# A change to a kernel

A Trainium2 kernel in raw Bass. Each change is traced through the code before it is run; then its result is given, and at the end why.

## The inputs

From the reference program:

~~~python
kernel_name = 'mk_seq_preln_d1_jaxref_r4_5c19c4'
~~~

The reference program's inputs, by name, type and shape:

~~~text
L0_attn_x: float32 [16, 512, 512]
L0_attn_Wq: float32 [256, 512]
L0_attn_Wk: float32 [256, 512]
L0_attn_Wv: float32 [512, 512]
L0_attn_Wog: float32 [512, 512]
L0_attn_Wig: float32 [8, 512]
L0_attn_big: float32 [8]
L0_attn_Wfg: float32 [8, 512]
L0_attn_bfg: float32 [8]
L0_attn_gamma: float32 [8, 64]
L0_attn_Wout: float32 [512, 512]
L0_ffn_w1: float32 [2048, 512]
L0_ffn_b1: float32 [2048]
L0_ffn_w2: float32 [512, 2048]
L0_ffn_b2: float32 [512]
~~~

## The kernel

This version passes the check below. Parts that the changes do not touch are left out, as marked.

~~~python
from contextlib import ExitStack
import concourse.bass as bass
from concourse import mybir
F32 = mybir.dt.float32
F16 = mybir.dt.float16
I32 = mybir.dt.int32
# ... lines 7 to 14 stand in the diff
LN_EPS = 1e-5
MASKED = -30000.0
X_SCALE = 2.0 ** 11
H_SCALE = 2.0 ** 12
TOP = 2.0 ** 15
TINY = 2.0 ** -100
HI, LO = 0, 1
def at(b, per, k):
    return b * per + k
class Chain:
    def __init__(self, b, per):
        self.b, self.per, self.n = b, per, 0
    def next(self):
        self.n += 1
        assert self.n <= self.per, self.n
# ... lines 30 to 32 left out
def block_program(nc, x, Wq, Wk, Wv, Wog, Wig, big, Wfg, bfg, gamma, Wout, w1, b1, w2, b2, out):
    B, S, D = x.shape
    QK, DV_ALL = Wq.shape[0], Wv.shape[0]
    NH, DHV = gamma.shape
    DQ = QK // NH
    FF = w1.shape[0]
    T = S // P
    KD = D // P
    NF = FF // P
    HG = NH * DQ // P
    H4 = NH // HG
    VA = DHV + 1
# ... lines 45 to 47 left out
    STACK = 2 * 32 + NH
    UNITS = FF * D // (P * D)
# ... lines 50 to 52 left out
    W_GATE, W_V, W_QK, W_O, W_OUT, W_GELU, GAMMA = range(7)
    EARLY, LATER = slice(W_GATE, W_QK), slice(W_QK, GAMMA)
    assert (T, KD, HG, QK, DV_ALL) == (4, 4, 2, 256, D)
# ... lines 56 to 61 left out
    U_T2 = -KD
# ... lines 63 to 67 left out
    with ExitStack() as ctx:
# ... lines 69 to 72 left out
        def sem(name):
            return ctx.enter_context(nc.semaphore(name))
        wT = sb("wT", [P, 2, KD, 4 * D], F16)
        wgT = sb("wgT", [P, KD, 2, P // 2], F16)
        w1T = sb("w1T", [P, KD, FF], F16)
# ... lines 78 to 81 left out
        ident = sb("ident", [P, P])
# ... lines 83 to 87 left out
        peak = sb("peak", [P, 7])
        bound = sb("bound", [P, 7])
# ... lines 90 to 92 left out
        gcol = sb("gcol", [P, KD])
        split_scale = sb("split_scale", [P, 2])
        evac = sb("evac", [P, 6])
        asum1, asum2 = sb("asum1", [P, UNITS // 2]), sb("asum2", [P, KD])
        w12 = sb("w12", [P, 4, 2])
# ... lines 98 to 100 left out
        xT = sb("xT", [P, 2, T, KD, P], F16)
        hoT = sb("hoT", [P, T, 2, KD, P], F16)
        x2T = sb("x2T", [P, 2, T, KD, P], F16)
        qT = sb("qT", [P, HG, S])
        kT = sb("kT", [P, HG, S])
        qw = sb("qw", [P, HG, LATE])
        fcol = sb("fcol", [P, HG, T - 1])
        vaug = sb("vaug", [P, T, NH, VA])
        sig = sb("sig", [P, T, D])
        dec = sb("dec", [P, NH, S])
        ktok = sb("ktok", [P, T - 1, QK])
        cst = sb("cst", [P, T - 1, HG, H4 * VA])
        g32 = sb("g32", [P, 2, S])
        gT = sb("gT", [P, 2, NF, S], F16)
        stack = sb("stack", [STACK, S])
        gtok = sb("gtok", [P, T, 3, NH])
# ... lines 117 to 123 stand in the diff
        cent = [kT[:, i, :] for i in range(2)]
        head_parts = [qT[:, i, :].bitcast(F16).rearrange("p (a d) -> p a d", a=2) for i in range(2)]
        square = ktok[:, 0:2, :]
        ahead_stats = g32[:, 0, 0:6 * T].rearrange("p (t n) -> p t n", n=6)
        k_halves, q_halves = (hoT[:, :, :, :, :].rearrange("p t a k c -> p (t a k c)")
                              .rearrange("p (u a g s) -> p u a g s", u=2, a=2, g=HG)[:, u, :, :, :] for u in range(2))
# ... lines 130 to 135 stand in the diff
        s_w2early = [sem(f"s_w2early{n}") for n in range(4)]
        s_const = sem("s_const")
        s_ident = sem("s_ident")
        s_pchain = sem("s_pchain")
# ... lines 140 to 145 stand in the diff
        s_scales = sem("s_scales")
        s_whi = sem("s_whi")
        s_wfill = sem("s_wfill")
        s_wfree = [sem(f"s_wfree{n}") for n in range(4)]
        s_abs = sem("s_abs")
        s_asum = sem("s_asum")
        s_allsum = sem("s_allsum")
        s_thr = sem("s_thr")
        s_low = [sem("s_low_pool"), sem("s_low_dve")]
        s_tern = sem("s_tern")
        s_ufill = sem("s_ufill")
        s_sign = sem("s_sign")
        s_low2, s_tern2 = sem("s_low2"), sem("s_tern2")
        s_ufill2 = sem("s_ufill2")
# ... lines 160 to 197 left out
        def pa_index(b, use):
            if isinstance(b, int) and b == 0:
                return KD + use + 2 * sum(use >= pair for pair in X_PAIRS)
            return at(b, PA_USES, 2 * KD + use)
        def pa_filled(b, use):
            return pa_index(b, use) + 1
        def pa_taken(b, use):
            if isinstance(b, int) and b == 0:
                return pa_index(b, use) // 2
            return at(b, PA_USES // 2, KD + use // 2)
        def pa_done(b, use):
            return pa_taken(b, use) + 1
        def x_index(b, k):
            return k if b == 0 else KD + X_PAIRS[k // 2] + k
# ... lines 212 to 216 left out
        def pf_index(fb, use):
            return use + (KD if isinstance(fb, int) and fb == B - 1 else 0)
# ... lines 219 to 224 left out
        def tok(t):
            return slice(t * P, (t + 1) * P)
        HALVES = (slice(0, T // 2), slice(T // 2, T))
        RES_TILES = (slice(0, T // 2), slice(T // 2, T - 1), slice(T - 1, T))
# ... lines 229 to 232 left out
        def heads(j):
            return ph[:, :, 0:H4 * VA].rearrange("p a (h v) -> p a h v", v=VA)[:, :, :, 0:DHV]
        def by_head(ap):
            return ap.rearrange("p (a h v) -> p a h v", a=HG, h=H4)
        wbank = [ps[:, 0, :], ps[:, 1, :], pf[:, 0, :], pf[:, 1, :]]
# ... lines 238 to 240 left out
        def weight_use(n):
            return (None, None) if n == USE_GATE else divmod(n - (n > USE_GATE), KD)
# ... lines 243 to 253 left out
        def pair_bank(q):
            return pf[:, q % 2, :].bitcast(F16).rearrange("p (u k c) -> p u k c", u=2, c=P)
# ... lines 256 to 260 left out
        def _(sp):
# ... lines 262 to 313 left out
                             parts2.rearrange("p a t d -> p (a t d)"), transpose=True).then_inc(x2T_loaded, 16)
            def transpose_x(b):
                sp.wait_ge(part1_ok, at(b, 1, -1))
                load_x(b + 1)
                sp.wait_ge(pa_fill, pa_filled(b - 1, U_O + KD - 1))
                residual(b - 1, RES_TILES[1])
                sp.dma_start(xT[:, :, :, :, :].rearrange("p a t k c -> p (a t k) c"),
                             parts1.rearrange("p a t d -> p (a t d)"), transpose=True).then_inc(xT_loaded, 16)
            def store(fb, t, wait=True):
                if wait:
                    result_ready(fb, t)
                sp.dma_start(out[fb, tok(t), :], x1b[:, t, :]).then_inc(out_stored[t], 16)
            def result_ready(fb, t):
                use = U_F2 + t
# ... lines 328 to 334 stand in the diff
                        result_ready(fb, j)
                    sp.wait_ge(ho_lo[j], at(b, 1, 1))
                    if j == T - 1:
                        residual(b, RES_TILES[2])
                    elif fb is not None:
                        store(fb, j, wait=False)
                    sp.dma_start(hoT[:, j, :, :, :].rearrange("p a k c -> p (a k) c"),
                                 head_parts[j % 2].rearrange("p a d -> p (a d)"),
                                 transpose=True).then_inc(hoT_loaded[j], 16)
                if fb is not None:
                    store(fb, T - 1)
            sp.wait_ge(pa_fill, x_index(0, KD - 1) + 1)
            load_x(1)
            gate_rows(0)
# ... lines 349 to 354 left out
            heads_out(0, None, lambda: sp.wait_ge(pa_fill, x_index(1, KD - 1) + 1), lambda: load_x(2))
# ... lines 356 to 362 left out
            residual(B - 1, RES_TILES[1])
            heads_out(B - 1, B - 2)
            for t in range(T):
                store(B - 1, t)
            for t in range(T):
                sp.wait_ge(out_stored[t], 16 * B)
        @block.gpsimd
        def _(pool):
            nc.gpsimd.memset(gate_bias[:, :], 0.0)
            nc.gpsimd.memset(peak[:, :], 0.0)
            nc.gpsimd.memset(th, 0.0).then_inc(s_const, 1)
            nc.gpsimd.memset(wgT[:, :, :, :], 0.0)
            nc.gpsimd.memset(ident[:, :], 0.0)
            nc.gpsimd.memset(causal[:, :], 0.0)
# ... lines 377 to 382 stand in the diff
            nc.gpsimd.affine_select(out=ident[:, :], in_=ident[:, :], compare_op=ALU.not_equal, fill=1.0,
                                    base=0, pattern=[[-1, P]], channel_multiplier=1)
            nc.gpsimd.affine_select(out=causal[:, :], in_=causal[:, :], compare_op=ALU.is_ge, fill=MASKED,
                                    base=0, pattern=[[1, P]], channel_multiplier=-1)
            nc.gpsimd.affine_select(out=own_head[:, :], in_=own_head[:, :], compare_op=ALU.is_ge, fill=0.0,
                                    base=0, pattern=[[-DQ, H4]], channel_multiplier=1).then_inc(s_pchain, 1)
            pool.wait_ge(s_pchain, 2)
# ... lines 390 to 398 stand in the diff
            def ternary_low():
                for u in range(0, UNITS, 2):
                    if u == 0:
                        pool.wait_ge(s_thr, 1)
                    if u >= 4:
                        pool.wait_ge(s_tern, u - 3)
                    nc.gpsimd.tensor_scalar(low(u), rows[:, u, :], nthr[:, 0:1], None, ALU.is_le).then_inc(s_low[0], 1)
            def decay(b):
                for n in range(NH // 2):
                    if n % 2 == 0:
                        pool.wait_ge(r_loaded[n // 2], at(b, 16, 16))
                    rows_of = dec[:, 2 * n:2 * n + 2, :].rearrange("p h (t s) -> p (h t) s", s=P)
                    nc.gpsimd.tensor_tensor(rows_of, rows_of,
                                            causal[:, :].unsqueeze(1).to_broadcast([P, 2 * T, P]),
                                            ALU.add).then_inc(masked, 1)
# ... lines 414 to 421 left out
                pool.wait_ge(pool_a, at(b, POOL_A, j + 1))
                hc = by_head(cent[j % 2])
                nc.gpsimd.tensor_tensor(hc, hc, per_head(hinv[:, :], DHV), ALU.mult).then_inc(hn_ok, 1)
            def gated_lo(b, j):
                pool.wait_ge(ho_hi, at(b, T, j + 1))
                nc.gpsimd.tensor_tensor(head_parts[j % 2][:, LO, :], cent[j % 2], head_parts[j % 2][:, HI, :],
                                        ALU.subtract).then_inc(ho_lo[j], 1)
            def residual_bias(b, t):
                use = U_Y + t
                pool.wait_ge(pa_free[use % 2], pa_done(b, use))
                if not (isinstance(b, int) and b == 0):
                    pool.wait_ge(out_stored[t], at(b, 16, 0))
                nc.gpsimd.tensor_tensor(x1b[:, t, :], xres[:, t, :], b2r[:, :], ALU.add).then_inc(x1b_ok, 1)
            def layer_norm2(b):
# ... lines 436 to 460 stand in the diff
                for j in range(1, T):
                    gated_lo(b, j - 1)
                    head_norm(b, j)
                gated_lo(b, T - 1)
                for t in range(T):
                    if t == 1 and b + 2 < B:
                        layer_norm(b + 2)
                    residual_bias(b, t)
                layer_norm2(b)
            sequence(0, True)
            for b in range(1, B - 1):
                sequence(b, True)
            sequence(B - 1, False)
        @block.scalar
        def _(act):
            def sum_squares(g):
                if g == G_V:
                    act.wait_ge(s_const, 1)
                elif g is None:
                    act.wait_ge(s_sums, 1)
                else:
                    act.wait_ge(s_sums, 2)
                if g is None:
                    act.wait_ge(s_wload[4], 32)
                    nc.scalar.activation(sig[0:GROWS, 0, :], th, ACT.Square,
                                         accum_out=peak[0:GROWS, W_GATE:W_GATE + 1]).then_inc(s_sums, 1)
                else:
                    act.wait_ge(s_wload[g], 32 if g == G_QK else 16)
                    nc.scalar.activation(sig[:, :, :], group_rows(g), ACT.Square,
                                         accum_out=peak[:, W_V + g:W_V + g + 1]).then_inc(s_sums, 1)
            def weights_hi(*uses):
                for n in uses:
# ... lines 493 to 496 left out
                    if g is None:
                        nc.scalar.activation(wgT[:, :, HI, 0:GROWS], wbank[w_bank(n)][:, 0:KD * GROWS].rearrange("p (k r) -> p k r", r=GROWS),
# ... lines 499 to 503 left out
            def replace_rows(g):
                act.wait_ge(s_wfill, (USES_V, USES_QK, USES_O)[g][-1] + 1)
                if g == G_O:
                    act.wait_ge(s_peak, 1)
                load_w1(act, g)
            sums = Chain(0, 4 + UNITS // 2)
            def absolute_sums2(*quarters):
                for n in quarters:
                    act.wait_ge(s_w2early[n], 16)
                    nc.scalar.activation(early_w2(n), early_w2(n), ACT.Abs, accum_out=asum2[:, n:n + 1]).then_inc(s_abs, 1)
                    sums.next()
            def absolute_sums1(*pairs):
                for n in pairs:
                    act.wait_ge(s_w12[0][n // 2], 16)
                    act.wait_ge(s_abs, sums.n)
# ... lines 519 to 521 left out
                    sums.next()
# ... lines 523 to 527 left out
            def signs(*pairs):
                for q in pairs:
# ... lines 530 to 534 left out
                    nc.scalar.activation(tern(2 * q), rows[:, 2 * q, :], ACT.Sign, bias=nthr[:, 1:2])
                    nc.scalar.activation(low(2 * q), rows[:, 2 * q, :], ACT.Sign, bias=thr[:, 1:2]).then_inc(s_sign, 1)
            def ternary2_out(*pairs):
                for q in pairs:
                    act.wait_ge(s_ufill2, q + 1)
                    for u in (2 * q, 2 * q + 1):
                        nc.scalar.activation(w2T[:, 4 * (u % 4):4 * (u % 4) + 4, tok(u // 4)],
                                             pf[:, u % 2, :].rearrange("p (k c) -> p k c", c=P),
# ... lines 543 to 554 left out
            def gates(b, fb):
# ... lines 556 to 581 left out
                if fb is not None:
# ... lines 583 to 586 left out
                if fb is not None:
# ... lines 588 to 603 left out
            def gate_columns(b):
                act.wait_ge(ph_fill, at(b, PH_USES, U_GT + 1))
                nc.scalar.activation(gtok[:, :, :, :], ph[:, 0, :].rearrange("p (t a h) -> p t a h", t=T, h=32)[:, :, 0:3, 0:NH],
# ... lines 607 to 623 left out
            def decay(b, first):
                act.wait_ge(masked, at(b, NH // 2, first // 2 + 1))
                if first == 0:
                    act.wait_ge(ph_free, at(b, PH_USES, U_GT + 1))
                for h in (first, first + 1):
                    for j in range(T):
                        last = nc.scalar.activation(dec[:, h, tok(j)], dec[:, h, tok(j)], ACT.Exp,
                                                    bias=gtok[:, j, ROW_C, h:h + 1])
                    last.then_inc(d_ok, 1)
            def split2_hi(fb, ks):
                for k in ks:
                    act.wait_ge(pf_fill, pf_filled(fb, U_T2 + k))
                    nc.scalar.activation(x2T[:, HI, :, k, :], by_tile(pf[:, (U_T2 + k) % 2, :]), ACT.Copy,
                                         scale=X_SCALE).then_inc(x2t_hi, 1)
            def gelu(fb, f):
# ... lines 639 to 644 left out
                nc.scalar.activation(g32[:, f % 2, :], pf[:, use % 2, :], ACT.Gelu, bias=b1c[:, f:f + 1],
# ... lines 646 to 657 left out
            def sequence(b, fb, ahead):
                gates(b, fb)
                run_f = fb is not None
# ... lines 661 to 732 left out
            split_hi(0, range(KD))
# ... lines 734 to 741 left out
            split2_hi(B - 1, range(KD))
# ... lines 743 to 745 left out
        @block.vector
        def _(dve):
            ch_setup = Chain(0, 99)
            def setup_step(ins):
                ins.then_inc(s_dchain, 1)
                dve.wait_ge(s_dchain, ch_setup.next())
            def largest():
                dve.wait_ge(s_ident, 1)
                for g in (G_O, G_OUT):
                    dve.wait_ge(s_wload[g], 16)
                    nc.vector.tensor_reduce(peak[:, W_V + g:W_V + g + 1], group_rows(g), AX.XY, ALU.max,
                                            apply_absolute_value=True)
                dve.wait_ge(s_small, 48)
                nc.vector.tensor_reduce(peak[:, GAMMA:GAMMA + 1], gcol[:, :], AX.X, ALU.max, apply_absolute_value=True)
# ... lines 760 to 773 stand in the diff
                setup_step(nc.vector.tensor_scalar(bits, bits, 0x7F800000, None, ALU.bitwise_and))
                setup_step(nc.vector.tensor_scalar(wscale[:, cols], floor2[:, cols], TOP, None, ALU.mult))
                setup_step(nc.vector.reciprocal(winv[:, cols], wscale[:, cols]))
                if step == 1:
                    dve.wait_ge(s_bias, 32)
                    nc.vector.tensor_scalar(gate_bias[:, :], gate_bias[:, :], 1.0 / CAP, None, ALU.mult)
                    nc.vector.tensor_scalar(evac[:, W_V:W_V + 1], winv[:, W_V:W_V + 1], 1.0 / X_SCALE, None, ALU.mult)
                    nc.vector.tensor_scalar(evac[:, W_GATE:W_GATE + 1], winv[:, W_GATE:W_GATE + 1], 1.0 / (X_SCALE * CAP), None,
                                            ALU.mult).then_inc(s_scales, 1)
                else:
                    qk = winv[:, W_QK:W_QK + 1]
                    nc.vector.tensor_scalar(evac[:, W_QK:W_QK + 1], qk, 1.0 / X_SCALE, None, ALU.mult)
                    nc.vector.tensor_scalar(evac[:, W_GELU:W_GELU + 1], qk, DQ ** -0.5 / X_SCALE, None, ALU.mult)
                    nc.vector.tensor_scalar(evac[:, W_O:W_O + 1], winv[:, W_O:W_O + 1], 1.0 / X_SCALE, None, ALU.mult)
# ... lines 788 to 791 left out
                dve.wait_ge(s_scales, step)
            def weights_lo(*uses):
                for n in uses:
                    g, k = weight_use(n)
                    dve.wait_ge(s_whi, n + 1)
                    if g is None:
                        hi, lo = (wgT[:, :, part, 0:GROWS] for part in (HI, LO))
                        src = wbank[w_bank(n)][:, 0:KD * GROWS].rearrange("p (k r) -> p k r", r=GROWS)
# ... lines 800 to 805 left out
            def thresholds():
                dve.wait_ge(s_abs, 4 + UNITS // 2)
                nc.vector.tensor_reduce(asums[:, 0:1], asum1[:, :], AX.X, ALU.add)
                nc.vector.tensor_reduce(asums[:, 1:2], asum2[:, :], AX.X, ALU.add).then_inc(s_asum, 1)
                dve.wait_ge(s_allsum, 1)
                setup_step(nc.vector.tensor_scalar(thr, totals, 1.0 / (FF * D), 0.7, ALU.mult, ALU.mult))
                nc.vector.tensor_scalar(nthr, thr, -1.0, None, ALU.mult).then_inc(s_thr, 1)
                dve.wait_ge(s_thr, 1)
            def ternary(*units):
                for u in units:
                    by_pool = u % 2 == 0
                    if not by_pool:
                        if u >= 4:
                            dve.wait_ge(s_tern, u - 3)
                        nc.vector.tensor_scalar(low(u), rows[:, u, :], nthr[:, 0:1], None, ALU.is_le).then_inc(s_low[1], 1)
# ... lines 821 to 823 left out
                    nc.vector.scalar_tensor_tensor(tern(u), rows[:, u, :], thr[:, 0:1], low(u), ALU.is_ge,
                                                   ALU.subtract).then_inc(s_tern, 1)
            def ternary2(q):
# ... lines 827 to 832 left out
                nc.vector.tensor_scalar(low(u), rows[:, u, :], nthr[:, 1:2], None, ALU.is_le).then_inc(s_low2, 1)
                dve.wait_ge(s_low2, q + 1)
                nc.vector.scalar_tensor_tensor(tern(u), rows[:, u, :], thr[:, 1:2], low(u), ALU.is_ge,
                                               ALU.subtract).then_inc(s_tern2, 1)
            def mean_var(stats, order, ch):
                nc.vector.tensor_tensor(mean[:, :], stats[:, :, 1], stats[:, :, 4], ALU.add)
                nc.vector.tensor_tensor(dif[:, :], stats[:, :, 1], stats[:, :, 4], ALU.subtract)
                nc.vector.tensor_tensor(dev[:, :], stats[:, :, 2], stats[:, :, 5], ALU.add).then_inc(order, 1)
# ... lines 841 to 843 left out
                nc.vector.tensor_scalar(dev[:, :], dev[:, :], 1.0 / D, LN_EPS, ALU.mult, ALU.add).then_inc(order, 1)
                dve.wait_ge(order, ch.next())
            def norm_stats(b, *tiles):
                xstats = stats if b < 2 else ahead_stats
                for t in tiles:
# ... lines 849 to 851 left out
                    if t == T - 1:
# ... lines 853 to 856 left out
                        nc.vector.tensor_tensor(ve[:, :], dif[:, :], dev[:, :], ALU.add).then_inc(var1, 1)
            def norm_apply(b):
                dve.wait_ge(rstd1_ok, at(b, 1, 1))
                for t in range(T):
                    nc.vector.tensor_scalar(xin[:, t, :], xin[:, t, :], mean[:, t:t + 1], rstd[:, t:t + 1],
                                            ALU.subtract, ALU.mult).then_inc(xn_ok, 1)
            def split_lo(b, ks):
                for k in ks:
                    n = x_index(b, k)
                    dve.wait_ge(x_hi, b * KD + k + 1)
# ... lines 867 to 876 left out
            def gate_decay(b, ch, between):
                dve.wait_ge(gate_lo, at(b, 1, 1))
                nc.vector.tensor_tensor(th, pa[0:GROWS, U_GATE % 2, :], th, ALU.add).then_inc(pa_free[U_GATE % 2], 1)
# ... lines 880 to 887 left out
                nc.vector.tensor_scalar(gu, ge, 1.0, None, ALU.add).then_inc(gate_dve, 1)
# ... lines 889 to 891 left out
                nc.vector.tensor_tensor(gf, gf, ge, ALU.add).then_inc(dve_a, 1)
# ... lines 893 to 896 left out
                nc.vector.tensor_tensor_scan(gu, gf, gi, 0.0, ALU.add, ALU.max).then_inc(gate_dve, 1)
                for j in range(T):
                    last = nc.vector.tensor_tensor_scan(gl[:, tok(j)], one[0:NH, :].to_broadcast([NH, P]), gf[:, tok(j)], 0.0,
                                                        ALU.mult, ALU.add)
                last.then_inc(dve_a, 1)
# ... lines 902 to 907 left out
                nc.vector.tensor_tensor(ge[:, 0:LATE].rearrange("h (c s) -> h c s", s=P),
                                        th[0:NH, P:S].rearrange("h (c s) -> h c s", s=P),
                                        gu[:, P - 1:LATE:P].unsqueeze(2).to_broadcast(list(chunks)), ALU.add)
                nc.vector.tensor_tensor(gf[:, 0:LATE].rearrange("h (c s) -> h c s", s=P),
                                        stack[0:NH, 0:LATE].rearrange("h (c s) -> h c s", s=P),
                                        th[0:NH, P - 1:LATE:P].unsqueeze(2).to_broadcast(list(chunks)),
                                        ALU.add).then_inc(gate_dve, 1)
# ... lines 915 to 938 left out
            def state(b, j):
                dve.wait_ge(ph_fill, at(b, PH_USES, U_U + j + 1))
                nc.vector.tensor_tensor(cst[:, j, :, :].rearrange("p a (h v) -> p a h v", v=VA),
                                        ph[:, :, 0:H4 * VA].rearrange("p a (h v) -> p a h v", v=VA),
# ... lines 943 to 949 left out
                if j >= 1:
                    for g in range(HG):
                        last = nc.vector.scalar_tensor_tensor(cst[:, j, g, :], cst[:, j - 1, g, :], fcol[:, g, j - 1:j],
                                                              cst[:, j, g, :], ALU.mult, ALU.add)
                    last.then_inc(c_ok, 1)
# ... lines 955 to 959 left out
            def head_stats(b, j, ch):
# ... lines 961 to 965 left out
                norm = ph[:, :, 0:H4 * VA].rearrange("p a (h v) -> p a h v", v=VA)[:, :, :, DHV]
                den_of = den[:, :].rearrange("p (a h) -> p a h", h=H4)
                nc.vector.tensor_tensor(den_of, norm, gtok[:, j, ROW_EM, :].rearrange("p (a h) -> p a h", h=H4), ALU.max)
                nc.vector.tensor_reduce(hsum[:, :].rearrange("p (a h) -> p a h", h=H4), heads(j), AX.X,
                                        ALU.add).then_inc(dve_a, 1)
# ... lines 971 to 974 left out
                nc.vector.tensor_scalar(den[:, :], den[:, :], MLSTM_EPS, None, ALU.add).then_inc(dve_a, 1)
# ... lines 976 to 980 left out
                if j > 0:
                    gated(b, j - 1)
                dve.wait_ge(sq_ok, at(b, T, j + 1))
                nc.vector.tensor_reduce(hsum[:, :], square.rearrange("p a (h v) -> p (a h) v", v=DHV), AX.X,
                                        ALU.add).then_inc(dve_a, 1)
# ... lines 986 to 988 left out
                nc.vector.scalar_tensor_tensor(hvar[:, :], hsum[:, :], 1.0 / DHV, den[:, :], ALU.mult,
                                               ALU.add).then_inc(hvar_ok, 1)
            def gated(b, j):
                dve.wait_ge(hn_ok, at(b, T, j + 1))
                if j == 0:
                    dve.wait_ge(sig_ok, at(b, 1, 1))
                    dve.wait_ge(qw_ok, at(b, 1, 1))
                nc.vector.scalar_tensor_tensor(cent[j % 2], cent[j % 2], H_SCALE, sig[:, j, :],
                                               ALU.mult, ALU.mult).then_inc(gated_ok, 1)
            def residual(b, t, ch):
# ... lines 999 to 1004 left out
                nc.vector.scalar_tensor_tensor(xres[:, t, :], pa[:, use % 2, :], evac[:, W_OUT:W_OUT + 1], xres[:, t, :],
                                               ALU.mult, ALU.add).then_inc(pa_free[use % 2], 1)
# ... lines 1007 to 1009 left out
                if t == T - 1:
                    mean_var(stats, dve_a, ch)
                    nc.vector.tensor_tensor(ve[:, :], dif[:, :], dev[:, :], ALU.add).then_inc(var2, 1)
# ... lines 1013 to 1018 left out
            def split2_lo(fb, ks):
                for k in ks:
                    use = U_T2 + k
                    dve.wait_ge(x2t_hi, k + 1)
                    nc.vector.scalar_tensor_tensor(x2T[:, LO, :, k, :], by_tile(pf[:, use % 2, :]), X_SCALE, x2T[:, HI, :, k, :],
                                                   ALU.mult, ALU.subtract).then_inc(pf_free[use % 2], 1)
            def gelu_lo(fb, f, after_parts=None):
                dve.wait_ge(g_hi, at(fb, NF, f + 1))
                if after_parts is not None and f == NF // 2:
# ... lines 1028 to 1030 left out
            def result(fb, t):
                use = U_F2 + t
                dve.wait_ge(pf_fill, pf_filled(fb, use))
                dve.wait_ge(x1b_ok, at(fb, T, t + 1))
                nc.vector.scalar_tensor_tensor(x1b[:, t, :], pf[:, use % 2, :], winv[:, W_GELU:W_GELU + 1], x1b[:, t, :],
                                               ALU.mult, ALU.add).then_inc(pf_free[use % 2], 1)
            def sequence(b, fb, ahead):
                ca = Chain(b, DVE_A)
                run_f = fb is not None
                gate_decay(b, ca, [lambda: norm2_apply(fb, (0, 1)) if run_f else scales(LATER, 2),
                                   lambda: norm2_apply(fb, (2, 3)) if run_f else weights_lo(*USES_QK)])
                if not run_f:
                    norm_stats(b + 1, *range(T))
                if run_f:
                    for n, half in enumerate(HALVES):
                        tokens2_lo(fb, half, n)
# ... lines 1047 to 1053 stand in the diff
                keys_first(b)
                chunk_decay(b)
# ... lines 1056 to 1061 stand in the diff
                        for f in fs:
                            gelu_lo(fb, f, b if ahead else None)
                hidden(0, 1)
                for n in range(NH):
                    if not run_f:
                        ternary(2 * n, 2 * n + 1)
                    weigh(b, n)
                    hidden(2 + n)
                    if n == 3:
                        keys_last(b)
                    if n == 5:
                        state(b, 0)
                def between(q, *uses):
                    if not run_f:
# ... lines 1076 to 1093 left out
                done(0)
                if run_f:
                    next_stats(0)
                between(2, *USES_OUT[0:2])
                head_stats(b, 1, ca)
                if run_f:
                    next_stats(1)
                split_next(0, 1)
                between(3, *USES_OUT[2:4])
                head_stats(b, 2, ca)
                done(1)
                if run_f:
                    next_stats(2)
                split_next(2, 3)
# ... lines 1108 to 1115 stand in the diff
                residual(b, 1, ca)
                if b + 2 < B:
                    norm_apply(b + 2)
                between(7)
                residual(b, 2, ca)
                done(3)
                residual(b, 3, ca)
                assert ca.n == DVE_A, ca.n
            norm_stats(0, *range(T))
            norm_apply(0)
            bounds(EARLY, 1)
            split_lo(0, (0, 1))
            scales(EARLY, 1)
            split_lo(0, (2, 3))
# ... lines 1130 to 1132 left out
            bounds(LATER, 2)
# ... lines 1134 to 1138 left out
            split2_lo(B - 1, range(KD))
# ... lines 1140 to 1144 left out
        def _(pe):
            PARTS = ((HI, HI), (HI, LO), (LO, HI))
            def weights(*uses):
                for n in uses:
                    g, k = weight_use(n)
                    bank = wbank[w_bank(n)]
                    if n == 0:
                        pe.wait_ge(s_ident, 1)
                    if g is None:
                        pe.wait_ge(s_wload[4], 32)
                    elif k == 0:
                        pe.wait_ge(s_wload[g], 32 if g == G_QK else 16)
                    if n >= 4:
                        pe.wait_ge(s_wfree[w_bank(n)], w_taken(n))
                    for i in range(4):
                        if g is not None:
                            last = nc.tensor.transpose(bank[:, tok(i)], group_rows(g)[:, i, tok(k)], ident[:, :])
                        else:
# ... lines 1163 to 1168 stand in the diff
            def ternary_transpose(q):
                pe.wait_ge(s_tern, 2 * q + 2)
                if q >= 2:
                    pe.wait_ge(pf_free[q % 2], q // 2)
                for i in range(2):
                    for k in range(KD):
                        last = nc.tensor.transpose(pair_bank(q)[:, i, k, :], tern(2 * q + i)[:, tok(k)], ident16[:, :])
                last.then_inc(s_ufill, 1)
            def ternary2_transpose(q):
                pe.wait_ge(s_sign, q + 1)
                pe.wait_ge(s_tern2, q + 1)
                for n in range(2):
                    pe.wait_ge(pf_free[n], PF_W1 + q)
                for k in range(KD):
                    nc.tensor.matmul(pf[:, 0, tok(k)], tern(2 * q)[:, tok(k)], ident16[:, :], start=True, stop=False)
                    nc.tensor.matmul(pf[:, 0, tok(k)], low(2 * q)[:, tok(k)], ident16[:, :], start=False, stop=True)
                    last = nc.tensor.matmul(pf[:, 1, tok(k)], tern(2 * q + 1)[:, tok(k)], ident16[:, :], start=True, stop=True)
                last.then_inc(s_ufill2, 1)
# ... lines 1187 to 1191 left out
            def take_pf(fb, use):
                pe.wait_ge(pf_free[use % 2], pf_taken(fb, use))
                return pf[:, use % 2, :]
# ... lines 1195 to 1197 left out
            def transposes(b, ks):
                for k in ks:
                    n = x_index(b, k)
                    bank = pa[:, n % 2, :]
                    if n >= 2:
                        pe.wait_ge(pa_free[n % 2], n // 2)
                    for t in range(T):
                        if k == 0:
                            pe.wait_ge(xn_ok, at(b, T, t + 1))
                        last = nc.tensor.transpose(bank[:, tok(t)], xin[:, t, tok(k)], ident[:, :])
                    last.then_inc(pa_fill, 1)
            def x_ready(b):
                if isinstance(b, int) and b <= 1:
                    for n in (x_index(b, KD - 2), x_index(b, KD - 1)):
# ... lines 1212 to 1214 left out
            def gates(b):
                bank = take_pa(b, U_GATE)
                for k in range(KD):
                    nc.tensor.matmul(bank, wgT[:, k, :, :].rearrange("p a r -> p (a r)"), xT[:, HI, :, k, :],
                                     start=(k == 0), stop=False, skip_group_check=True)
                    last = nc.tensor.matmul(bank[0:P // 2, :], wgT[:, k, HI, :], xT[:, LO, :, k, :],
                                            start=False, stop=(k == KD - 1), skip_group_check=True)
                last.then_inc(pa_fill, 1)
            def features(b, use, col):
                bank = take_pa(b, use)
                for k in range(KD):
                    for n, (ws, xs) in enumerate(PARTS):
                        last = nc.tensor.matmul(bank, wT[:, ws, k, col:col + P], xT[:, xs, :, k, :],
                                                start=(k == 0 and n == 0), stop=(k == KD - 1 and n == 2))
                last.then_inc(pa_fill, 1)
            def tokens(b, use, src, col):
                bank = take_pa(b, use)
                for k in range(KD):
                    for n, (xs, ws) in enumerate(PARTS):
                        last = nc.tensor.matmul(bank, src[:, xs, k, :], wT[:, ws, k, col:col + D],
                                                start=(k == 0 and n == 0), stop=(k == KD - 1 and n == 2))
                last.then_inc(pa_fill, 1)
            def gate_columns(b):
                take_ph(b, U_GT)
                pe.wait_ge(gate_act, at(b, 5, 5))
                for t in range(T):
                    last = nc.tensor.transpose(ph[:, 0, t * P:t * P + STACK], stack[:, tok(t)],
                                               ident[0:STACK, 0:STACK])
                last.then_inc(ph_fill, 1)
            def key_tokens(chunk, bank):
                for g in range(HG):
                    last = nc.tensor.transpose(bank[:, tok(g)], kT[:, g, tok(chunk)], ident[:, :])
                return last
# ... lines 1248 to 1256 left out
            def outer(b, j):
# ... lines 1258 to 1264 left out
                for g in range(HG):
                    last = nc.tensor.matmul(ph[:, g, 0:H4 * VA], ktok[:, j, tok(g)],
                                            vaug[:, j, g * H4:(g + 1) * H4, :], start=True, stop=True)
                last.then_inc(ph_fill, 1)
            def scores(b, pair):
# ... lines 1270 to 1275 left out
                for j in range(T):
                    for i, (ks, qs) in enumerate(PARTS):
                        for n in heads_of:
                            g, h = divmod(n, H4)
                            rows_of = slice(h * DQ, (h + 1) * DQ)
                            last = nc.tensor.matmul(ps[:, n % 2, tok(j)], k_halves[rows_of, ks, g, tok(j)],
                                                    q_halves[rows_of, qs, g, tok(j)], start=(i == 0), stop=(i == 2))
                last.then_inc(ps_fill, 1)
            def chunk_state(b, j):
# ... lines 1285 to 1293 left out
                if j > 0:
                    for g in range(HG):
                        nc.tensor.matmul(ph[:, g, 0:H4 * VA], qw[:, g, tok(j - 1)], cst[:, j - 1, g, :],
                                         start=True, stop=False, skip_group_check=True)
            def chunk_head(b, j, h):
                g, i = divmod(h, H4)
                last = nc.tensor.matmul(ph[:, g, i * VA:(i + 1) * VA], dec[:, h, tok(j)], vaug[:, j, h, :],
                                        start=(j == 0 and i == 0), stop=(i == H4 - 1), skip_group_check=True)
                if h == NH - 1:
                    last.then_inc(ph_fill, 1)
# ... lines 1304 to 1306 left out
            def transposes2(fb, ks):
                for k in ks:
                    bank = take_pf(fb, U_T2 + k)
                    for t in range(T):
                        if k == 0:
                            pe.wait_ge(xn2_ok, at(fb, T, t + 1))
                        last = nc.tensor.transpose(bank[:, tok(t)], xres[:, t, tok(k)], ident[:, :])
                    last.then_inc(pf_fill, 1)
            def up(fb, f):
                bank = take_pf(fb, U_F1 + f)
                for k in range(KD):
# ... lines 1318 to 1321 left out
                    for part in (HI, LO):
                        last = nc.tensor.matmul(bank, w1T[:, k, tok(f)], x2T[:, part, :, k, :],
                                                start=(k == 0 and part == HI), stop=(k == KD - 1 and part == LO))
                last.then_inc(pf_fill, 1)
            def down(fb, t, fs, b=None, j=None):
                bank = take_pf(fb, U_F2 + t) if fs[0] == 0 else pf[:, (U_F2 + t) % 2, :]
                if j is not None:
                    chunk_state(b, j)
                for f in fs:
                    if t == 0 and (f % 4 == 0 or f >= NF - 4):
                        pe.wait_ge(gs_ok, at(fb, NF, max(f + 1, min(f + 4, NF - 4))))
                    for part in (HI, LO):
                        last = nc.tensor.matmul(bank, gT[:, part, f, tok(t)], w2T[:, f, :],
                                                start=(f == 0 and part == HI), stop=(f == NF - 1 and part == LO),
                                                skip_group_check=True)
                        if f == NF - 1 and part == LO:
                            last.then_inc(pf_fill, 1)
                        if j is not None:
                            chunk_head(b, j, 2 * (f - fs[0]) + part)
            QUARTERS = [range(NF // 4 * i, NF // 4 * (i + 1)) for i in range(4)]
            def sequence(b, fb, ahead):
                def hidden(*fs):
                    if fb is not None:
                        for f in fs:
                            up(fb, f)
                def model(t, *quarters):
                    if fb is not None:
                        for q in quarters:
                            down(fb, t, QUARTERS[q])
                def chunk(j, t, q):
                    if fb is not None:
                        down(fb, t, QUARTERS[q], b, j)
                    else:
                        chunk_state(b, j)
                        for h in range(NH):
                            chunk_head(b, j, h)
                first = fb is None
                def prepare(*uses):
                    if first:
                        weights(*uses)
                if first:
                    weights_ready(USE_GATE)
                gates(b)
                prepare(*USES_QK[0:2])
                if first:
# ... lines 1367 to 1372 stand in the diff
                    weights_ready(*USES_QK)
                for n in range(HG):
                    features(b, U_K + n, C_QK + QK + n * P)
                    prepare(USES_O[n + 2])
                gate_columns(b)
                for n in range(HG):
                    features(b, U_Q + n, C_QK + n * P)
                if first:
                    weights_ready(*USES_O)
# ... lines 1382 to 1387 stand in the diff
                for n in range(NH):
                    if n % 2 == 0:
                        scores(b, n // 2)
                    if first:
                        ternary_transpose(n)
                    hidden(2 + n)
                def between(q, *uses):
                    if first:
                        ternary2_transpose(q)
                        weights(*uses)
                def transpose_next(*ks):
                    if first:
                        transposes(b + 1, ks)
                outer(b, 1)
# ... lines 1402 to 1418 left out
                model(2, 3)
                between(3)
                if first:
                    weights_ready(*USES_OUT)
                project(b, 0)
                model(3, 0, 1)
                between(4)
                project(b, 1)
                model(3, 2, 3)
                between(5)
                project(b, 2)
                between(6)
                between(7)
                project(b, 3)
# ... lines 1433 to 1439 stand in the diff
            for b in range(1, B - 1):
                sequence(b, b - 1, True)
            sequence(B - 1, B - 2, False)
            transposes2(B - 1, range(KD))
            for f in range(NF):
                up(B - 1, f)
            for t in range(T):
                down(B - 1, t, range(NF))
_INS = ["x", "Wq", "Wk", "Wv", "Wog", "Wig", "big", "Wfg", "bfg", "gamma", "Wout"]
_FFN = ["w1", "b1", "w2", "b2"]
def kernel(**inputs):
    import numpy as np
    import concourse.bacc as bacc
    from concourse.bass_utils import run_bass_kernel_spmd
# ... lines 1454 to 1463 left out
~~~

## The check

Each version is built for the chip and then run in the instruction-level simulator with its race detector on. The run must end, and the outputs must be finite and agree with the reference within bounds. A version can fail by a data race, a semaphore race, a deadlock, NaN or inf, wrong values, a read of memory that it has not written, or a refusal by the build. The simulator fills memory that was never written with NaN and refuses most reads of bytes that still belong to an earlier tile.

## Change 1, to the kernel above

~~~diff
--- before.py
+++ after.py
@@ -7,8 +7,6 @@
 ALU = mybir.AluOpType
 ACT = mybir.ActivationFunctionType
 AX = mybir.AxisListType
-RMAX = bass.bass_isa.ReduceOp.max
-RADD = bass.bass_isa.ReduceOp.add
 P = 128
 CAP = 15.0
 MLSTM_EPS = 1e-6
@@ -117,7 +115,9 @@
         stats = sb("stats", [P, T, 6])
         mean, dif, dev, ve, rstd = (sb(n, [P, T]) for n in ("mean", "dif", "dev", "ve", "rstd"))
         den, hsum, hvar, hinv = (sb(n, [P, NH]) for n in ("den", "hsum", "hvar", "hinv"))
-        asums, totals, thr, nthr = (w12[:, i, :] for i in range(4))
+        asums, thr, nthr = (w12[:, i, :] for i in (0, 2, 3))
+        scratch = cst[:, 0, :, :].rearrange("p g n -> p (g n)")
+        ones, peaks, peak_col = scratch[:, 0:P], scratch[0:7, P:P + 7], scratch[0:7, P + 8:P + 9]
         gu, gl = g32[0:NH, 0, :], g32[0:NH, 1, :]
         gi, gf = kT[0:NH, 0, :], kT[0:NH, 1, :]
         th, ge = qT[0:GROWS, 0, :], qT[0:NH, 1, :]
@@ -130,6 +130,7 @@
         parts1, parts2 = (gT[:, LO, n * NF // 2:(n + 1) * NF // 2, :].rearrange("p (a t) d -> p a t d", a=2) for n in (1, 0))
         rows = gT[:, :, :, :].bitcast(F32).rearrange("p a n s -> p (a n s)").rearrange("p (n s) -> p n s", s=D)
         pa, pf, ps, ph = pb("pa"), pb("pf"), pb("ps"), pb("ph")
+        peak_rows, peak_all, totals = ph[0:7, 0, 0:P], ph[:, 1, 0:7], pf[:, 0, 0:2]
         s_wload = [sem(f"s_wload{g}") for g in range(5)]
         s_bias, s_small = sem("s_bias"), sem("s_small")
         s_w12 = [[sem(f"s_w{w}load{n}") for n in range(4)] for w in (1, 2)]
@@ -140,6 +141,8 @@
         s_dchain = sem("s_dchain")
         s_sums = sem("s_sums")
         s_peak = sem("s_peak")
+        s_rows = sem("s_rows")
+        s_rowmax = sem("s_rowmax")
         s_allmax = sem("s_allmax")
         s_bound = sem("s_bound")
         s_rbound = sem("s_rbound")
@@ -328,7 +331,7 @@
                 sp.wait_ge(pf_free[use % 2], pf_done(fb, use))
             def heads_out(b, fb, transposed=None, load=None):
                 for j in range(T):
-                    if load is not None and j == T - 1:
+                    if load is not None and j == T - 2:
                         transposed()
                         load()
                     if fb is not None and j < T - 1:
@@ -377,6 +380,7 @@
             nc.gpsimd.memset(own_head[:, :], 1.0)
             nc.gpsimd.memset(one[:, :], 1.0)
             nc.gpsimd.memset(stack[:, :], 0.0)
+            nc.gpsimd.memset(ones, 1.0)
             nc.gpsimd.memset(half[:, :], -0.5)
             nc.gpsimd.memset(vaug[:, :, :, DHV:VA], 1.0).then_inc(s_pchain, 1)
             pool.wait_ge(s_pchain, 1)
@@ -390,9 +394,6 @@
             nc.gpsimd.affine_select(out=own_head[:, :], in_=own_head[:, :], compare_op=ALU.is_ge, fill=0.0,
                                     base=DQ - 1, pattern=[[DQ, H4]], channel_multiplier=-1)
             nc.gpsimd.tensor_copy(ident16[:, :], ident[:, :]).then_inc(s_ident, 1)
-            def w_sums():
-                pool.wait_ge(s_asum, 1)
-                nc.gpsimd.partition_all_reduce(totals, asums, P, RADD).then_inc(s_allsum, 1)
             def layer_norm(b):
                 pool.wait_ge(var1, at(b, 1, 1))
                 nc.gpsimd.tensor_tensor(rstd[:, :], ve[:, :], half[:, 0:T], ALU.pow).then_inc(rstd1_ok, 1)
@@ -436,25 +437,18 @@
                 pool.wait_ge(var2, at(b, 1, 1))
                 nc.gpsimd.tensor_tensor(rstd[:, :], ve[:, :], half[:, 0:T], ALU.pow).then_inc(rstd2_ok, 1)
             layer_norm(0)
-            def bounds(cols, sums, peaks, step):
-                pool.wait_ge(s_sums, sums)
-                if peaks:
-                    pool.wait_ge(s_peak, peaks)
+            def bounds(cols, step):
                 n = cols.stop - cols.start
-                last = cols.stop + (cols == LATER)
-                nc.gpsimd.partition_all_reduce(bound[:, cols.start:last], peak[:, cols.start:last], P,
-                                               RMAX).then_inc(s_allmax, 1)
                 pool.wait_ge(s_bound, step)
                 nc.gpsimd.tensor_tensor(floor2[:, cols], bound[:, cols], half[:, 0:n], ALU.pow).then_inc(s_rbound, 1)
-            bounds(EARLY, 2, 0, 1)
-            bounds(LATER, 3, 1, 2)
+            bounds(EARLY, 1)
+            bounds(LATER, 2)
             def sequence(b, ahead):
                 first = isinstance(b, int) and b == 0
                 if first:
                     layer_norm(b + 1)
                 decay(b)
                 if first:
-                    w_sums()
                     ternary_low()
                 weigh_queries(b)
                 head_norm(b, 0)
@@ -760,14 +754,21 @@
                 nc.vector.tensor_reduce(peak[:, W_GELU:W_GELU + 1], b1c[:, :], AX.X, ALU.max,
                                         apply_absolute_value=True).then_inc(s_peak, 1)
             def bounds(cols, step):
+                dve.wait_ge(s_rows, step)
+                setup_step(nc.vector.tensor_reduce(peak_col, peak_rows, AX.X, ALU.max))
+                nc.vector.tensor_scalar(peaks, ident[0:7, 0:7], peak_col, None, ALU.mult).then_inc(s_rowmax, 1)
                 dve.wait_ge(s_allmax, step)
-                if step == 2:
+                if step == 1:
+                    nc.vector.tensor_scalar(bound[:, cols], peak_all[:, cols], TINY, None, ALU.max).then_inc(s_bound, 1)
+                else:
+                    later = slice(cols.start, cols.stop + 1)
+                    setup_step(nc.vector.tensor_copy(bound[:, later], peak_all[:, later]))
                     gelu, wout, gmax = (bound[:, c:c + 1] for c in (W_GELU, W_OUT, GAMMA))
                     setup_step(nc.vector.tensor_scalar(gelu, gelu, float(D), None, ALU.add))
                     magnitudes = bound[:, W_O:GAMMA]
                     setup_step(nc.vector.scalar_tensor_tensor(magnitudes, magnitudes, 1.0, magnitudes, ALU.mult, ALU.mult))
                     setup_step(nc.vector.tensor_scalar(wout, wout, gmax, gmax, ALU.mult, ALU.mult))
-                nc.vector.tensor_scalar(bound[:, cols], bound[:, cols], TINY, None, ALU.max).then_inc(s_bound, 1)
+                    nc.vector.tensor_scalar(bound[:, cols], bound[:, cols], TINY, None, ALU.max).then_inc(s_bound, 1)
             def scales(cols, step):
                 dve.wait_ge(s_rbound, step)
                 bits = floor2[:, cols].bitcast(I32)
@@ -1047,7 +1048,6 @@
                 else:
                     weights_lo(*USES_O[0:2])
                 if not run_f:
-                    norm_apply(b + 1)
                     weights_lo(*USES_O[2:4])
                 split_parts(b, ca, U_K, kT[:, :, :], k_halves)
                 split_parts(b, ca, U_Q, qT[:, :, :], q_halves)
@@ -1056,6 +1056,7 @@
                 if run_f and ahead:
                     tokens_lo(b + 1)
                 if not run_f:
+                    norm_apply(b + 1)
                     thresholds()
                 def hidden(*fs):
                     if run_f:
@@ -1108,8 +1109,8 @@
                 head_stats(b, 3, ca)
                 done(2)
                 next_stats(*(range(3, T) if run_f else range(T)))
+                gated(b, 3)
                 between(4)
-                gated(b, 3)
                 between(5)
                 residual(b, 0, ca)
                 between(6)
@@ -1163,6 +1164,16 @@
                             last = nc.tensor.transpose(bank[:, i * GROWS:(i + 1) * GROWS], th[:, tok(i)],
                                                        ident[0:GROWS, 0:GROWS])
                     last.then_inc(s_wfill, 1)
+            def maxima(sums, peak_count, step):
+                pe.wait_ge(s_sums, sums)
+                if peak_count:
+                    pe.wait_ge(s_peak, peak_count)
+                nc.tensor.transpose(peak_rows, peak[:, :], ident[:, :]).then_inc(s_rows, 1)
+                pe.wait_ge(s_rowmax, step)
+                nc.tensor.matmul(peak_all, ones[0:7, :], peaks, start=True, stop=True).then_inc(s_allmax, 1)
+            def weight_sums():
+                pe.wait_ge(s_asum, 1)
+                nc.tensor.matmul(totals, ones, asums, start=True, stop=True).then_inc(s_allsum, 1)
             def weights_ready(*uses):
                 for n in uses:
                     pe.wait_ge(s_wfree[w_bank(n)], w_taken(n) + 1)
@@ -1367,6 +1378,8 @@
                     weights_ready(*USES_V)
                 for t in range(T):
                     tokens(b, U_V + t, xT[:, :, t, :, :], C_V)
+                    if first and t == 0:
+                        maxima(3, 1, 2)
                     prepare(*USES_QK[t + 2:t + 3])
                 prepare(*USES_O[0:2])
                 if first:
@@ -1382,6 +1395,8 @@
                 key_tokens_first(b)
                 for n in range(T):
                     tokens(b, U_O + n, xT[:, :, n, :, :], C_O)
+                    if first and n == 1:
+                        weight_sums()
                 key_tokens_last(b)
                 outer(b, 0)
                 hidden(0, 1)
@@ -1433,7 +1448,9 @@
                 if ahead:
                     x_ready(b + 1)
             weights(*USES_V)
-            transposes(0, range(KD))
+            transposes(0, (0, 1))
+            maxima(2, 0, 1)
+            transposes(0, (2, 3))
             weights(USE_GATE)
             x_ready(0)
             sequence(0, None, True)
~~~

### Trace

**1. Hunks in order.**
- RMAX and RADD go.
- `scratch` aliases `cst[:, 0]`: `ones`, `peaks`, `peak_col`. `totals` leaves `w12`.
- `peak_rows` is `ph[0:7, 0, 0:P]`, `peak_all` is `ph[:, 1, 0:7]`, `totals` is `pf[:, 0, 0:2]`.
- New semaphores `s_rows` and `s_rowmax`.
- In `heads_out`, the load moves from j = 3 to j = 2.
- Pool gains `memset(ones, 1.0)` and loses `w_sums` and the all-reduces.
- DVE `bounds` gets a row maximum and a diagonal, and reads `peak_all`.
- `norm_apply(b + 1)` moves behind `chunk_decay`; `gated(b, 3)` moves before `between(4)`.
- PE gains `maxima` and `weight_sums`, called at three places.

**2. Space and shapes.** DV_ALL = 512. The eight heads implied by `QK` = 256 and HG = 2 give DHV = 64 and VA = 65, so `scratch` has 2·4·65 = 520 columns. `ones` takes 0..127, `peaks` 128..134, `peak_col` 136. No overlap. `transpose(peak_rows, peak, ident)` turns [128, 7] into [7, 128]. The matmul of `ones[0:7, :]` with [7, 7] gives [128, 7]. `totals` is [128, 2]. Each PSUM output lies in one bank, and PE and DVE are the only users. The PE operands are in SBUF.

**3. Arithmetic.** `peaks` is `ident[0:7, 0:7]` times the per-partition maximum, hence diagonal. Ones times that diagonal gives every partition the seven maxima, each a maximum plus zeros. Unwritten columns in step 1 hold the zero of `memset(peak[:, :], 0.0)`. For totals, the all-ones matrix sums `asums` over 128 partitions, the same sum the all-reduce formed. Both matmuls have `start=True`, so stale written-bits do not matter.

**4. First writes of the new operands.** `ones` is set before `s_pchain` reaches 1. Pool waits for that and later raises `s_ident`. PE waits `s_ident` in `weights` for n = 0, before `maxima`. DVE reads `ident` only after `s_rows`, which PE raises later still. Both reads are covered.

**5. PE reads all of `peak` in step 1. Can another column be written meanwhile?** The old reduce took columns 0..1 only. DVE writes columns O, OUT, GAMMA and GELU in `largest()`. Its call is not printed. The printed DVE opening runs `bounds(EARLY, 1)`, which waits for `s_rows` 1, and the unprinted lines 1130 to 1132 follow. ACT writes column QK in `sum_squares(G_QK)` after `s_sums` 2, which does not order it behind the transpose. If that call follows `split_hi(0, range(KD))`, the wait for x transposes 2 and 3 orders it, because PE issues these after `maxima(2, 0, 1)` and matmuls complete in program order. The place of the call is left out. This stays an open risk, not a finding.

**6. Step 1 progress.** PE fills two x banks, then waits for `s_sums` 2 and `s_rowmax` 1. DVE gets to `bounds(EARLY, 1)` after `norm_apply(0)`, which needs only Pool's `layer_norm(0)`. It needs no x transpose, since `split_lo` comes after. ACT must produce two sums before waiting for x tile 2; that call order is not printed.

**7. Reuse of the small buffers in step 2.** PE rewrites `peak_rows` after having waited `s_rowmax` 1, whose instruction follows DVE's reduce. DVE rewrites `peaks` after `s_allmax` 1. PE rewrites `peak_all` after `s_rowmax` 2, which DVE raises after its step-1 read of `peak_all`. Every pair is ordered.

**8. Does step 2 wait for itself?** DVE stands in `bounds(LATER, 2)` until `s_rows` 2. PE reaches `maxima(3, 1, 2)` after `gates`, two QK weight uses, `weights_ready(*USES_V)` and value tile 0. That needs `weights_lo` for V and the gate before `bounds(LATER, 2)` on DVE. Three lines (1130 to 1132) stand there; the five behind it have to hold the sequence calls and the last norm. The room fits but the lines are not visible. Bank use: x takes pa indices 0..3, the gate 4, value tile 0 takes 5. Tile 0 needs the release of x index 3 by `split_lo(0, (2, 3))`, which is earlier. Tile 1 would need the gate bank, released in `gate_decay` after `bounds(LATER, 2)`. The call sits at `t == 0`, so that cycle is avoided.

**9. `ph` after step 2.** `gate_columns` writes bank 0, whose reader finished before `s_rowmax` 2. The first later write to bank 1 is `outer(b, 0)`. Before it comes `weights_ready(*USES_QK)`, which needs `scales(LATER, 2)`, behind DVE's read of `peak_all`. Closed.

**10. `totals` in pf bank 0.** Weight uses shared this bank. `weights_ready(*USES_O)` precedes the output-gate tokens, so DVE has released it. The next writer is `ternary_transpose(0)` behind `s_tern` 2, and DVE reads `totals` in `thresholds` before any `ternary`. No collision and no overwritten sum.

**11. `weight_sums` progress.** PE stops after output-gate tile 1 until `s_asum`. DVE first runs `keys_first`, `chunk_decay` and `norm_apply(1)`. Their PE producers, `key_tokens_first` and `gate_columns`, are issued earlier; the norm needs Pool's `layer_norm(1)`, first in its sequence. ACT must finish 4 + 8 = 12 absolute sums without needing tile 2. ACT's order there is left out.

**12. `cst[:, 0]` taken back.** `state(b, 0)` runs at n = 5, after `thresholds` waited for `s_allsum`, raised by the last reader of `ones`. Closed.

**13. Moved DVE and SP code.** `norm_apply(1)` still precedes `split_next(0, 1)`. The earlier load at j = 2 waits for block 1's x transposes. DVE consumes them in `split_next(2, 3)`, before `head_stats(b, 3)` and its `gated(2)`, so j = 2 output is not needed for them by any printed line. `gated(b, 3)` needs `hn_ok` 4; Pool's `gated_lo(2)` stands before it and needs ACT's `ho_hi` 3. Its `gated_ok` 3 comes from inside `head_stats(b, 3)`. Whether ACT places `ternary2_out(4)` before that high part is not printed.

**14. Removed Pool waits.** Pool's next reads are `bound` behind `s_bound` and `rows` behind `s_thr`; both are raised after the new PE results are consumed. Step-2 writes of `bound` use columns from W_QK up, apart from Pool's step-1 columns.

**15. Weighing.** No printed line yields a fault. The riskiest access is the whole-`peak` transpose of step 1, which would be closed if x transposes 2 and 3 precede the QK sum through `split_hi`. Next come possible cycles through ACT's unseen order. The placements at `t == 0` and between x pairs fit the bank counts, so the forecast is a pass with moderate doubt.

Verdict before the run: it passes the check (chance of passing: 69 in 100).

### Result

The version failed with a data race.

~~~text
RaceCondition: Single-core race (core 0)
READ(peak) without proper synchronization with prior op WRITE(peak) which is Activation instruction #3, but this READ is only synchronized with Activation instructions through #2.
Prior Instruction I-1630 : ACT Activation wait:S[s_wload1]>=32 out=[dt.float32@sig_set:[[2048, 128], [1, 2048]], dt.float32@peak_set+2:[[7, 128], [1, 1]]] in=[dt.float32@gT_set+2048:[[8192, 128], [1, 2048]], 0, 1, 0] func=ActivationFunctionType.Square  update:S[s_sums]++1
Current Instruction I-9517 :  PE Matmult wait:S[s_sums]>=2 out=[dt.float32@ph_set:[[1024, 7], [1, 128]]] in=[dt.float32@ident_set:[[128, 128], [1, 128]], dt.float32@peak_set:[[7, 128], [1, 7]]] start_tensor_calc=True stop_tensor_calc=True is_transpose=True tile_size=(128, 32) tile_position=(0, 0)  update:S[s_rows]++1
~~~

## Trying a fix

Step 5 left this open: ACT I-1630 writes `peak` column 2, its third `s_sums` count; PE I-9517 reads all seven columns after two. `maxima(2, 0, 1)` set it off. The repair can count that write; three suffices, and `maxima(3, 1, 2)` already counts it.

~~~diff
--- before.py
+++ after.py
@@ -1450,5 +1450,5 @@
             weights(*USES_V)
             transposes(0, (0, 1))
-            maxima(2, 0, 1)
+            maxima(3, 0, 1)
             transposes(0, (2, 3))
             weights(USE_GATE)
~~~

The third count comes with the reported write, so the transpose follows it. The race shows that this write does not wait for anything behind the transpose, so the longer wait should close no cycle. The DVE writes in `largest()` likely sit behind `bounds(EARLY, 1)`, which waits for `s_rows`. What remains is a later fault that the first one hid, such as ACT's unseen order around `weight_sums` or the moved load. Chance of passing: 77 in 100.

The patched version passed the check.

The pass confirms that the third count orders the reported write before the transpose and closes no cycle in the simulator; no chip ran it. The race is cured, but with more order than step 1's values need: the early bounds, which use columns 0 and 1, now wait for the QK sum as well. Narrowing the transpose in `maxima` to the needed columns is another place to mend, and the row maximum, the diagonal and the matmul would have to be narrowed with it: the row maximum would otherwise read rows of `peak_rows` that step 1 no longer writes, and the diagonal and the matmul would in turn read rows of `peak_col` and `peaks` that are no longer written. The place of `largest()` in the forecast was a guess at left-out lines.

## Why change 1 failed

A read of bytes that another engine writes needs an order with that write, and the message states that PE's read is ordered with ACT only through instruction #2; the Trainium skill's page "Trainium Architecture — The Big Picture" calls unsynchronised concurrent access to the same memory a real hazard. Before the change, the slice `peak[:, cols.start:last]` kept step 1 to two columns.

On a chip the numbers would likely survive (not run). Column 2 reaches only row 2, its diagonal factor for columns 0 and 1 is zero, step 1 keeps only `peak_all[:, cols]`, and step 2 transposes again. A finite early value, zero or the sum, does no damage.

The trace in hindsight. Step 5 found the right pair and then let it go: "This stays an open risk, not a finding." It looked for an order through `split_hi`, and assumed that an unprinted call place might supply one. The printed lines pointed the other way: the branches of `sum_squares` make G_QK wait for `s_sums` 2, exactly PE's threshold, and no printed wait stood between the two. The race rules out the order through `split_hi`.

Step 15, "No printed line yields a fault", overrode step 5 and rated a read with no ordering line as a pass.

Step 2 takes eight heads from `QK` = 256 and HG = 2, which do not fix NH alone; another line, such as the unit counts in `ternary(2 * n, 2 * n + 1)`, would have been needed too. Nothing in the result turns on it.

The cycles that steps 8, 11 and 13 left open did not show: the patched version ran to its end.

To carry over. When a change replaces a sliced read by a read of the whole buffer, list the writer of every added column and check that the reader's wait covers that writer's increment, directly or through a chain of waits, or that the writer is ordered after the read. If the writer itself starts at the same value the reader waits for, that value does not order the two.
